# A change to a kernel

A Trainium2 kernel in raw Bass. Each change is traced through the code before it is run; then its result is given, and at the end why.

## The inputs

From the reference program:

~~~python
kernel_name = 'mk_adaln_d1_jaxref_r4_555c22'
~~~

The reference program's inputs, by name, type and shape:

~~~text
L0_attn_x: float32 [4, 512, 512]
L0_attn_Wq: float32 [512, 2048]
L0_attn_bq: float32 [2048]
L0_attn_Wk: float32 [512, 2048]
L0_attn_bk: float32 [2048]
L0_attn_Wv: float32 [512, 2048]
L0_attn_bv: float32 [2048]
L0_attn_Wo: float32 [2048, 512]
L0_attn_bo: float32 [512]
L0_ffn_gate_weight: float32 [8, 512]
L0_ffn_w_gate: float32 [8, 352, 512]
L0_ffn_w_up: float32 [8, 352, 512]
L0_ffn_w_down: float32 [8, 512, 352]
L0_ffn_sw_gate: float32 [704, 512]
L0_ffn_sw_up: float32 [704, 512]
L0_ffn_sw_down: float32 [512, 704]
L0_c: float32 [4, 512]
L0_wmod: float32 [512, 3072]
~~~

## The kernel

This version passes the check below. Parts that the changes do not touch are left out, as marked.

~~~python
from contextlib import ExitStack
import numpy as np
import concourse.bass as bass
from concourse import mybir
F32 = mybir.dt.float32
F32R = mybir.dt.float32r
I32 = mybir.dt.int32
U32 = mybir.dt.uint32
ALU = mybir.AluOpType
ACT = mybir.ActivationFunctionType
AX_X = mybir.AxisListType.X
P = 128
D = 512
DC = D // P
B = 4
T = 512
TT = T // P
NT = B * TT
N = B * T
H = 16
HP = H // 2
# ... lines 22 to 24 left out
E = 8
F = 352
FC = 3
FK = [P, P, F - 2 * P]
NX = E + 2
WG, WU, WD = 0, DC * F, 2 * DC * F
WE = 2 * DC * F + FC * D
# ... lines 32 to 59 left out
PT_AT = [0, T, 2 * T]
PT_BANKS = [4, 5, 0]
S_PARTS = [(0, 1), (2,), (3,)]
# ... lines 63 to 65 left out
PT_LEN = [T, T, 2 * P]
# ... lines 67 to 74 left out
    [("plain", 0), ("plain", 1), 0, ("plain", 2), ("plain", 3)]
    + [v for v in range(1, NV) if UNITS[HALVES[v][0]][0] == "q"])}
# ... lines 77 to 87 stand in the diff
G_SUM, W_SUM, U_SUM, C22, C11, C12, C21 = 1, 2, 3, 4, 5, 6, 7
def sum_count(v, what):
# ... lines 90 to 112 left out
def coefficients():
    e, t, j = np.arange(E), np.arange(NT), np.arange(NSLOT)
    rows = {
# ... lines 116 to 128 left out
def adaln_layer(nc, x, wq, bq, wk, bk, wv, bv, wo, bo, gate_t, wexp, c_t, wmod, ident_in, causal_in,
                tri_in, coef_in, out):
    ctx = ExitStack()
    with ctx:
        def sem(name):
            return ctx.enter_context(nc.semaphore(name))
        def sbuf(scope, name, shape, dt=F32):
            return scope.enter_context(nc.sbuf_tensor(name, shape, dt))
# ... lines 137 to 139 left out
        q_d = dram("q_transposed", (B, H, P, T))
        k_d = dram("keys", (NIT, P, 2, 2, T))
        h_d = dram("h_parts", (2, 2, P, 2, T))
# ... lines 143 to 146 left out
        bank = [ctx.enter_context(nc.psum_tensor(f"bank{i}", [P, T], F32)) for i in range(8)]
        ident = sbuf(ctx, "ident", [P, P])
        causal = sbuf(ctx, "causal", [P, P])
        bq_c = sbuf(ctx, "bq_c", [P, H])
        bk_c = sbuf(ctx, "bk_c", [P, H])
        bv_c = sbuf(ctx, "bv_c", [P, H])
        modc = sbuf(ctx, "modc", [P, 2, DC, B])
        bo_b = sbuf(ctx, "bo_b", [P, D])
        acc = sbuf(ctx, "acc", [P, NT, D])
        mh = sbuf(ctx, "minus_half", [P, TT])
        stat = sbuf(ctx, "stat", [P, TT, 6])
        mv = sbuf(ctx, "mean_var", [P, TT, 2])
        ve = sbuf(ctx, "var_eps", [P, TT])
        rs0 = sbuf(ctx, "rstd_seed", [P, TT])
# ... lines 161 to 166 stand in the diff
            return acc_cols[:, at:at + width].rearrange(f"p ({dims}) -> p {dims}", **sizes)
        stage = [chunks(s * DC * D, "c n", c=DC, n=D) for s in range(3)]
        x_in = chunks(3 * DC * D, "i n", i=TT, n=D)
        w_x = chunks(3 * DC * D, "c n", c=DC, n=D)
        raw = [chunks(k * DC * 2 * P, "c n", c=DC, n=2 * P) for k in range(2)]
        s_raw = chunks(DC * D, "s c n", s=4, c=2, n=P)
        ct = [acc_cols[:, at:at + T] for at in (DC * D + 2 * T, DC * D + 3 * T)]
        e1_s, g_s, w_s, u_s = (acc_cols[:, 2 * DC * D + k * T:2 * DC * D + (k + 1) * T] for k in range(4))
        s12 = ExitStack()
        h_hi = sbuf(s12, "h_hi", [P, B * DC, T], F32R)
        h_lo = sbuf(s12, "h_lo", [P, B * DC, T], F32R)
        s1 = ExitStack()
# ... lines 179 to 181 left out
        t_both = [sbuf(s1, "t_parts0", [P, 12, T], F32R)]
# ... lines 183 to 185 left out
        t_both.append(sbuf(s1, "t_parts1", [P, 12, T], F32R))
        u_hi, u_lo = [], []
        for k in range(2):
            u_hi.append(sbuf(s1, f"unit_hi{k}", [P, 4 * D], F32R))
            u_lo.append(sbuf(s1, f"unit_lo{k}", [P, 4 * D], F32R))
        s1k = ExitStack()
        s1r = ExitStack()
        k_ring = sbuf(s1r, "k_ring", [P, 4, 2, T], F32R)
        s1r.close()
        sbuf(s1k, "k_ring_first", [P, 3, 2, T], F32R)
        mod_a = sbuf(s1k, "mod_a", [B, D])[:, :]
        mod_s = sbuf(s1k, "mod_s", [B, D])[:, :]
        s1k.close()
# ... lines 199 to 212 stand in the diff
                return (h_hi, h_lo)[which][:, (2 * k + 1) * DC:(2 * k + 1) * DC + 2, :]
            at = 6 * which + {3: 0, 4: 2, 2: 4}[j]
# ... lines 215 to 226 left out
        k_even = sbuf(s2, "k_even", [P, 2, 2, T], F32R)
        q_hi = sbuf(s2, "q_hi", [P, 2, T], F32R)
        q_lo = sbuf(s2, "q_lo", [P, 2, T], F32R)
        k_odd = sbuf(s2, "k_odd", [P, 2, 2, T], F32R)
# ... lines 231 to 305 left out
        modw_ld = {0: sem("modw_ld0"), 1: sem("modw_ld1"), 3: sem("modw_ld_later"), 2: sem("modw_ld2")}
        modw_ld[4] = modw_ld[5] = modw_ld[3]
# ... lines 308 to 314 left out
        mod_full = sem("mod_full")
        mod_ev = sem("mod_ev")
        mod_st = sem("mod_st")
        modt_full = sem("modt_full")
        modc_ok = sem("modc_ok")
# ... lines 320 to 334 left out
        t_ok = sem("t_ok")
# ... lines 336 to 339 left out
        q_ev = sem("q_ev")
# ... lines 341 to 354 left out
        acc_ok = sem("acc_ok")
# ... lines 356 to 364 left out
        s_exp = sem("s_exp")
# ... lines 366 to 429 left out
        def wait_apart(eng, *waits):
            waits = [(s, v if isinstance(v, int) else eng.to_reg(v)) for s, v in waits]
            eng.wait_ge(c_ld, 16)
            for s, v in waits:
                eng.wait_ge(s, v)
# ... lines 435 to 440 left out
        def walk_steps(eng, step):
            step(0, 0, True, False)
            with eng.Fori(0, HP - 1) as p:
# ... lines 444 to 458 left out
        k_v = k_d.rearrange("n p k h t -> p n (k h t)")
        def stage1_over(eng):
# ... lines 461 to 467 stand in the diff
        def finished(i):
            return f_ok, i + 1
        @block.sync
        def _(sp):
            sp.dma_start(c_in[:, :, :], c_t.rearrange("(c p) b -> p c b", p=P)).then_inc(c_ld, 16)
            def mod_weights(m, to):
                sp.dma_start(to, wmod_v[:, :, m * D:(m + 1) * D]).then_inc(modw_ld[m], 16)
# ... lines 475 to 478 left out
            mod_weights(0, stage[0])
            for t in range(TT):
                sp.dma_start(x_in[:, t, :], x_t[:, t, :]).then_inc(x0_ld[t], 16)
            mod_weights(1, stage[1])
# ... lines 483 to 488 left out
            mod_weights(3, mod_early[:, 0])
            mod_weights(2, mod_early[:, 1])
            sp.dma_start(xs[1], x_t[:, TT:2 * TT, :]).then_inc(x_ld[0], 16)
            sp.wait_ge(mod_full, 1)
            raw_weights(0)
# ... lines 494 to 503 stand in the diff
                for which, part in enumerate((h_hi, h_lo)):
# ... lines 505 to 508 left out
            def plain(b):
                for j in range(4):
                    sp.wait_ge(q_ev, b * 4 + j + 1)
# ... lines 512 to 514 left out
                if b == 1:
                    store_mod(3)
            def half(v):
                i, s = HALVES[v]
                kind, pair = UNITS[i]
                if v in RAW:
# ... lines 521 to 532 stand in the diff
                                              ((half_ok, sum_count(v, C11)), b0, 0, 0),
# ... lines 534 to 537 left out
                else:
                    kv = K_NO[v]
                    for k, (done, count, b, h) in enumerate(((k22_ok, kv + 1, b1, 1), (kl_ok, 3 * kv + 1, b0, 0),
                                                             (kl_ok, 3 * kv + 2, b1, 0), (kl_ok, 3 * kv + 3, b0, 1))):
                        e = ring_slot(4 * kv + k)
                        sp.wait_ge(done, count)
# ... lines 544 to 549 stand in the diff
                    sp.wait_ge(w_full, 7 * (NV - 2))
# ... lines 551 to 595 left out
            def load_shared(k, at, end):
                src = slice(E * WE + at, E * WE + end)
                for w, wx_d in ((w_hi, wx_hi_d), (w_lo, wx_lo_d)):
                    if k == 0:
                        sp.dma_start(w[:, 0:WUA].bitcast(F32).rearrange("p (c n) -> p c n", c=DC)[:, :, 0:F],
                                     wx_d[:, src].rearrange("p (c n) -> p c n", c=DC)).then_inc(we_ld[k], 16)
                    else:
                        to = slice(at + DC * E, end + DC * E)
                        sp.dma_start(w[:, to].bitcast(F32), wx_d[:, src]).then_inc(we_ld[k], 16)
            def step(p, b, first, last):
                n = p * B + b
                tail = b - 1 if isinstance(p, int) and p == HP - 1 else -1
                if tail == 2:
# ... lines 609 to 620 left out
                if b == 1 and count:
# ... lines 622 to 627 stand in the diff
                        load_xr(tail)
# ... lines 629 to 643 left out
                if not last and tail != 1:
                    sp.wait_ge(q_ok, n * 2 + 4)
# ... lines 646 to 651 stand in the diff
                    sp.wait_ge(h2_st, 16)
                    load_xin(0)
                    load_xr(tail)
                    sp.wait_ge(v_full, NIT * 2)
                    for k in range(2):
# ... lines 657 to 671 stand in the diff
            def load_w(e, s):
# ... lines 673 to 730 left out
            for i, t in enumerate(GATHER):
                sp.wait_ge(*finished(i))
                sp.dma_start(out_t[:, t, :], acc[:, t, :]).then_inc(out_st, 16)
            sp.wait_ge(out_st, 16 * NT)
        @block.gpsimd
        def _(pool):
# ... lines 737 to 741 left out
            def sums(i):
                w, k = raw[i % 2], 4 * i
                pool.wait_ge(raw_ld[i % 2], 16 * (i // 2 + 1))
                pool.wait_ge(*((ul_ok, 2 * i) if i else (mod_full, 2)))
                w11, w12, w21, w22 = (w[:, c:c + 2, h * P:(h + 1) * P] for h in range(2) for c in (0, 2))
                pool.tensor_tensor(s_raw[:, 0], w21, w22, ALU.add).then_inc(sum_ok, 1)
                pool.tensor_tensor(s_raw[:, 2], w11, w21, ALU.subtract).then_inc(sum_ok, 1)
                pool.wait_ge(sum_ok, k + 1)
                pool.tensor_tensor(s_raw[:, 1], s_raw[:, 0], w11, ALU.subtract).then_inc(sum_ok, 1)
                pool.wait_ge(sum_ok, k + 3)
                pool.tensor_tensor(s_raw[:, 3], w12, s_raw[:, 1], ALU.subtract).then_inc(sum_ok, 1)
            seed(0)
# ... lines 754 to 761 stand in the diff
            q_nat_lo = q_lo[:, :, :].rearrange("p h (r j) -> p h r j", j=H)
# ... lines 763 to 769 left out
            def half(v):
                if v in SUMS:
                    sums(SUMS[v])
                if v in K_NO:
# ... lines 774 to 777 left out
                    for k, src in ((1, e1_s), (2, ct[0]), (3, ct[1])):
# ... lines 779 to 781 left out
                        pool.tensor_tensor(ring[e][:, 1, :], src, ring[e][:, 0, :].bitcast(F32),
# ... lines 783 to 791 left out
            def c_pre(b, tiles=range(TT)):
                for t in tiles:
                    a = acc[:, b * TT + t, :]
                    pool.wait_ge(wo_add, (NIT - B + b) * TT + t + 1)
                    pool.tensor_tensor(a, a, mods[:, b, 0, :], ALU.mult).then_inc(x1_scaled, 1)
# ... lines 797 to 803 left out
            def c_rows(b, t):
                row, n = h2[:, t, :], b * TT + t + 1
                pool.wait_ge(c_xa, n)
                pool.tensor_tensor(row, row, mods[:, b, 2, :], ALU.mult).then_inc(c_scaled, 1)
                pool.wait_ge(c_scaled, n)
                pool.tensor_tensor(row, row, mods[:, b, 1, :], ALU.add).then_inc(h2_ok, 1)
            def c_seed_of(b):
# ... lines 811 to 815 left out
                pool.tensor_tensor(nt1[:, :], rs0[:, :], rs0[:, :], ALU.mult).then_inc(c_seed, 1)
                pool.wait_ge(c_seed, b * C_SEED + 2)
                pool.tensor_tensor(nt2[:, :], nt1[:, :], ve[:, :], ALU.mult).then_inc(c_seed, 1)
                pool.wait_ge(c_seed, b * C_SEED + 3)
                pool.tensor_scalar(nt1[:, :], nt2[:, :], -0.5, 1.5, ALU.mult, ALU.add).then_inc(c_seed, 1)
                pool.wait_ge(c_seed, b * C_SEED + 4)
                pool.tensor_tensor(rstd[:, :], nt1[:, :], rs0[:, :], ALU.mult).then_inc(c_seed, 1)
                pool.wait_ge(c_seed, b * C_SEED + 5)
                pool.tensor_tensor(nt2[:, :], mv[:, :, 0], rstd[:, :], ALU.mult).then_inc(c_seed, 1)
                pool.wait_ge(c_seed, b * C_SEED + 6)
                pool.tensor_scalar(nt1[:, :], nt2[:, :], -1.0, None, ALU.mult).then_inc(c_seed, 1)
            def step(p, b, first, last):
# ... lines 828 to 831 left out
                tail = b - 1 if at_end else -1
# ... lines 833 to 839 left out
                def bias_rows(m):
                    for t in range(m * TT, m * TT + TT):
                        pool.tensor_copy(acc[:, t, :], bo_b[:, :]).then_inc(acc_ok, 1)
# ... lines 843 to 850 left out
                if first:
                    split_q(1)
                    pool.wait_ge(kh_ok, 4 * NK)
                    bias_rows(1)
# ... lines 855 to 868 left out
                if tail == 1:
# ... lines 870 to 875 stand in the diff
                    loaded(0)
                    c_pre(0)
                if tail == 1:
# ... lines 879 to 882 left out
                if tail == 2:
# ... lines 884 to 894 left out
            def add_y(t, n, s):
                wait_apart(pool, (y_gb, n + 1))
                pool.tensor_tensor(acc[:, bass.ds(t, 1), :], acc[:, bass.ds(t, 1), :], y_sb[:, s, :].unsqueeze(1),
# ... lines 898 to 932 left out
            def tile_match(c):
                pool.wait_ge(tile_eq_ok, c + 1)
                pool.tensor_tensor(tile_hot[:, c, :, :], tile_eq[:, c, :, :],
                                   cf("token", NT).unsqueeze(2).to_broadcast([P, NT, NOH]),
                                   ALU.mult).then_inc(tile_hot_ok, 1)
# ... lines 938 to 982 left out
        def _(act):
            act.wait_ge(c_ld, 16)
            act.activation(c_silu[:, :, :], c_in[:, :, :], ACT.Silu).then_inc(silu_c, 1)
            for m in range(2):
                act.wait_ge(mod_full, m + 1)
                act.activation(mod_row[m], bank[(6, 0)[m]][0:B, :], ACT.Copy).then_inc(mod_ev, 1)
            def hidden(b, i):
                act.wait_ge(modc_ok, 2)
                if b >= 2:
                    act.wait_ge(t_ok, 4)
                act.wait_ge(tx_full, b * TT + i + 1)
                src = bank[turned_bank(b, i)]
                for c in range(DC):
                    ins = act.activation(hr[:, b % 2, c, i * P:(i + 1) * P], src[:, c * P:(c + 1) * P], ACT.Identity,
                                         bias=modc[:, 0, c, b:b + 1], scale=modc[:, 1, c, b:b + 1])
                ins.then_inc(hf_a, 1)
            def high(b, i):
                act.wait_ge(*hidden_ok(b, i))
                act.activation(h_hi[:, b * DC:(b + 1) * DC, i * P:(i + 1) * P], hr[:, b % 2, :, i * P:(i + 1) * P],
                               ACT.Copy).then_inc(hhi_ok, 1)
            def t_high(k, parts):
                for j in parts:
# ... lines 1005 to 1008 left out
                    act.activation(t_part(j, k, 0), t_raw(j), ACT.Copy).then_inc(t_hi_ok, 1)
            def unit_high(i):
# ... lines 1011 to 1016 left out
                act.activation(nat[0][s], raw[i % 2], ACT.Copy).then_inc(uh_ok, 1)
                act.wait_ge(sum_ok, 4 * i + 4)
                act.activation(s_w[0][s], s_raw, ACT.Copy).then_inc(uh_ok, 1)
# ... lines 1020 to 1028 stand in the diff
            high(0, 1)
            hidden(0, 3)
            high(0, 2)
            high(0, 3)
            act.wait_ge(const_ld, 5 * 16)
            def plain(b):
                for j in range(4):
                    act.wait_ge(q_full, b * 4 + j + 1)
                    if b:
# ... lines 1038 to 1044 stand in the diff
                        act.wait_ge(mod_full, 4)
                        act.activation(mod_raw, bank[7][0:B, :], ACT.Copy)
                        act.activation(mod_row[3], bank[6][0:B, :], ACT.Copy).then_inc(mod_ev, 1)
# ... lines 1048 to 1054 left out
            def bias_rows(b):
                act.activation(acc[:, b * TT:(b + 1) * TT, :], bo_b[:, :].unsqueeze(1).to_broadcast([P, TT, D]),
                               ACT.Copy).then_inc(acc_ok, 1)
            def half(v):
# ... lines 1059 to 1067 left out
                act.activation(e1_s, bank[half_banks(v)[0]][:, :], ACT.Copy).then_inc(e1_ok, 1)
                if v in PREPARE:
# ... lines 1070 to 1082 stand in the diff
                        n = 4 * K_NO[v] + k
                        e = ring_slot(n)
# ... lines 1085 to 1091 stand in the diff
                        act.activation(ring[e][:, 0, :], src, ACT.Copy).then_inc(kh_ok, 1)
            stage1_order(plain, half)
            stage1_over(act)
            def step(p, b, first, last):
                n = p * B + b
                def exps(i, m):
                    h, rows = i // 3, S_PARTS[i % 3]
# ... lines 1099 to 1101 left out
                    for r in rows:
                        at = ROW_AT[r] - ROW_AT[rows[0]]
# ... lines 1104 to 1107 left out
                    ins.then_inc(s_exp, 1)
                def normalise(i, m):
                    h, rows = i // 3, S_PARTS[i % 3]
                    act.wait_ge(inv_ok, m * 6 + (i + 1))
                    for r in rows:
                        part = prob[:, h, ROW_AT[r]:ROW_AT[r] + (r + 1) * P]
                        ins = act.activation(part, part, ACT.Copy, scale=row_inv[:, h, r:r + 1])
                    ins.then_inc(p_ok, 1)
                def v_part(g):
# ... lines 1117 to 1119 left out
                    act.activation(v_hi[:, 2 * g:2 * g + 2, :], bank[g][:, :].rearrange("p (i n) -> p i n", i=2),
                                   ACT.Copy).then_inc(v_hi_ok, 1)
                def pt_part(h, g):
# ... lines 1123 to 1125 left out
                    act.activation(pt_hi[:, h, PT_AT[g]:PT_AT[g] + PT_LEN[g]], bank[PT_BANKS[g]][:, 0:PT_LEN[g]],
                                   ACT.Copy).then_inc(pt_hi_ok, 1)
                def o_part(h):
                    free = [(wo_full, n * TT)] if h == 0 and not first else []
                    wait_apart(act, *free, (o_full, n * 2 + (h + 1)))
# ... lines 1131 to 1196 left out
            def job(n, s, prev, nxt, tile=None, route=False):
                act.wait_ge(gt_full, n + 1)
                if route:
                    act.activation(lg[:, bass.ds(n, 1), :], bank[0][:, F:WGA].unsqueeze(1), ACT.Copy).then_inc(lg_ok, 1)
# ... lines 1201 to 1216 left out
            def y_part(m, s):
# ... lines 1218 to 1220 left out
                act.activation(y_sb[:, s, :], bank[4 + s][:, :], ACT.Copy).then_inc(y_ev, 1)
# ... lines 1222 to 1257 left out
        def _(pe):
            def mm3(dst, terms):
                k, last = 0, 3 * len(terms) - 1
                for sh, sl, mh_, ml in terms:
                    for a, m in ((sh, mh_), (sh, ml), (sl, mh_)):
                        ins = pe.matmul(dst, a, m, start=(k == 0), stop=(k == last))
# ... lines 1264 to 1272 stand in the diff
                    ins = pe.matmul(bank[to][0:B, :], c_silu[:, c, :], w[:, c, :], start=(c == 0), stop=(c == DC - 1))
                ins.then_inc(mod_full, 1)
            def transposes(b, i):
# ... lines 1276 to 1279 left out
                for c in range(DC):
                    dst = bank[turned_bank(b, i)]
                    ins = pe.transpose(dst[:, c * P:(c + 1) * P], xs[b][:, i, c * P:(c + 1) * P], ident[:, :])
                ins.then_inc(tx_full, 1)
            mod_piece(0, stage[0], 6)
            mod_piece(1, stage[1], 0)
            pe.wait_ge(const_ld, 5 * 16)
            transposes(0, 0)
            for m in range(2):
                pe.wait_ge(mod_ev, m + 1)
                for c in range(DC):
                    ins = pe.transpose(bank[7][:, (m * DC + c) * B:(m * DC + c + 1) * B],
                                       mod_row[m][:, c * P:(c + 1) * P], ident[0:B, 0:B])
            ins.then_inc(modt_full, 1)
            for i in range(1, TT):
                transposes(0, i)
# ... lines 1296 to 1303 stand in the diff
                for j in range(4):
                    if PLAIN_FREE[b][j]:
                        pe.wait_ge(*PLAIN_FREE[b][j])
                    mm3(bank[PLAIN_BANKS[b][j]][:, :],
# ... lines 1308 to 1312 left out
                    if (b, j) == (2, 1):
                        pe.wait_ge(*reader(0, 6))
                        for i in range(TT):
                            transposes(3, i)
            def half(v):
                i, s = HALVES[v]
                k = (i + 1) % 2
                to = half_banks(v)
                if v == 0:
                    free = [(mod_ev, 3), (modc_ok, 2)] + [(q_ev, 5 + j) for j in range(4)] + [reader(0, 0)]
                else:
                    free = []
# ... lines 1325 to 1333 stand in the diff
                def sum_w(j):
                    return [[part[k][:, j, c, :] for part in s_w] for c in range(2)]
                def rows(c0):
                    return [(h_hi[:, at + c0 + c, :], h_lo[:, at + c0 + c, :]) for c in range(2)]
                def t_rows(j):
                    hi, lo = (t_part(j, s, which) for which in range(2))
                    return [(hi[:, c, :], lo[:, c, :]) for c in range(2)]
                def product(j, ws, ms):
                    if free[j]:
                        pe.wait_ge(*free[j])
                    q = 0
                    for (a_hi, a_lo), (m_hi, m_lo) in zip(ws, ms):
                        for a, m in ((a_hi, m_hi), (a_hi, m_lo), (a_lo, m_hi)):
                            ins = pe.matmul(bank[to[j]][:, :], a, m, start=q == 0, stop=q == 5)
                            q += 1
                    ins.then_inc(w_full, 1)
                def t_ready(j):
                    if v < 2:
                        pe.wait_ge(t_ok, 4 * s + j)
                pe.wait_ge(ul_ok, 2 * i + 1)
                product(0, plain_w(0, 0), rows(0))
# ... lines 1355 to 1376 stand in the diff
            def out_tile(m, pair, i, after):
                if i == 0:
# ... lines 1379 to 1385 left out
            def step(p, b, first, last):
                n = p * B + b
                def scores(i, m, s):
                    h, rows = i // 3, S_PARTS[i % 3]
# ... lines 1390 to 1394 left out
                    if not (first and m is n):
                        pe.wait_ge(s_exp, m * 6 + (i - 1))
                    elif i in S_AGAIN:
                        pe.wait_ge(s_exp, S_AGAIN[i])
                    for r in rows:
                        w = (r + 1) * P
                        at = ROW_AT[r] - ROW_AT[rows[0]]
                        dst = bank[s_bank(i, first and m is n)][:, at:at + w]
                        for k, (a, key) in enumerate(((q_hi, 0), (q_hi, 1), (q_lo, 0))):
                            ins = pe.matmul(dst, a[:, h, r * P:w], k_both[s][:, key, h, 0:w], start=(k == 0),
                                            stop=(k == 2))
                    ins.then_inc(s_full, 1)
                def values(t):
# ... lines 1408 to 1414 left out
                    rows = slice(t * P, (t + 1) * P)
# ... lines 1416 to 1434 left out
                def weigh(h):
                    if not first:
                        pe.wait_ge(o_ok, n * 2 + (h - 1))
                    for g, blocks in enumerate(PT_GROUPS):
                        pe.wait_ge(pt_ok, n * 6 + (3 * h + g + 1))
                        pe.wait_ge(v_ok, n * 2 + (1 if g == 0 else 2))
                        for k, at in blocks:
# ... lines 1442 to 1444 left out
                            for q, (a, m) in enumerate(((v_hi, pt_hi), (v_hi, pt_lo), (v_lo, pt_hi))):
                                ins = pe.matmul(bank[6 + h][:, k * P:T], a[:, k, vals], m[:, h, cols],
                                                start=(k == 0 and q == 0), stop=(g == 2 and q == 2))
                    ins.then_inc(o_full, 1)
                def project(i):
                    if not first:
                        free = [None, (v_ok, n * 2 + 1), (wo_add, n * TT - 3), (wo_add, n * TT - 2)][i]
                        out_tile(n - 1, p if b > 0 else p - 1, i, free)
# ... lines 1453 to 1470 left out
                project(3)
                scores(5, n, here)
# ... lines 1473 to 1479 stand in the diff
                if not last:
                    scores(0, n + 1, there)
                else:
                    turn_rows(0, 0, loaded(0, 0, False))
# ... lines 1484 to 1489 stand in the diff
                if not (isinstance(n, int) and n == 0):
                    pe.wait_ge(xt_ok, n)
# ... lines 1492 to 1501 left out
            def half(n, s, wofs, which, route):
# ... lines 1503 to 1506 left out
                at = (WG, WUA if route else WU)[which]
# ... lines 1508 to 1524 left out
            def down(m, s, wofs, free, at=WD):
                pe.wait_ge(ht_ok, m + 1)
                if free:
                    pe.wait_ge(*free)
# ... lines 1529 to 1591 left out
            for n in range(NT + 1, R0):
                job(n, n % 2, W1, W1, free=(y_gb, n - 2),
                    amid=(lambda: slot_tokens(TOKENS_AT.index(n))) if n in TOKENS_AT else None)
# ... lines 1595 to 1603 left out
            for r in range(NSLOT):
                n = r + R0
                pe.wait_ge(w_ready, r + 1)
                job(n, r % 2, at[r], at[r - 1] if r else W1, free=(y_gb, n - 2) if r < 3 else (y_ev, r - 2),
                    gathered=r + 1 < NSLOT, ahead=lambda: next_offset(r + 1))
            pe.wait_ge(w_ld[0], 32 * (E // 2 + 1))
            job(Z0, 1, 0, at[NSLOT - 1], free=(y_ev, NSLOT - 2))
            for n in range(Z0 + 1, NJ):
                k = n - Z0
                job(n, n % 2, 0, 0, nxt=n + 1 < NJ, free=(y_ev, NSLOT + k - 2) if k < 3 else (y_gb, R0 + k - 2))
# ... lines 1614 to 1616 left out
        def _(dve):
            dc = [0]
            def link(ins):
                dc[0] += 1
# ... lines 1621 to 1638 stand in the diff
                for i in range(TT):
# ... lines 1640 to 1647 left out
            def normalise(b):
                dve.wait_ge(ln_var, b + 1)
                dve.wait_ge(ln_seed, b + 1)
                seed = ln_rs0[:, b, :]
                link(dve.tensor_tensor(nt1[:, :], seed, seed, ALU.mult))
                link(dve.tensor_tensor(nt2[:, :], nt1[:, :], ln_ve[:, b, :], ALU.mult))
                link(dve.tensor_scalar(nt1[:, :], nt2[:, :], -0.5, 1.5, ALU.mult, ALU.add))
                link(dve.tensor_tensor(rstd[:, :], nt1[:, :], seed, ALU.mult))
                for i in range(TT):
                    dve.tensor_scalar(xs[b][:, i, :], xs[b][:, i, :], ln_mv[:, b, i, 0:1], rstd[:, i:i + 1],
                                      ALU.subtract, ALU.mult).then_inc(xn_ok, 1)
            def hidden(b, i):
                dve.wait_ge(tx_full, b * TT + (i + 1))
                if b >= 2:
                    dve.wait_ge(t_ok, 4)
                src = bank[turned_bank(b, i)]
                for c in range(DC):
                    ins = dve.tensor_scalar(hr[:, b % 2, c, i * P:(i + 1) * P], src[:, c * P:(c + 1) * P],
                                            modc[:, 1, c, b:b + 1], modc[:, 0, c, b:b + 1], ALU.mult, ALU.add)
                ins.then_inc(hf_d, 1)
            def h_low(b, i):
                dve.wait_ge(hhi_ok, b * TT + (i + 1))
                to = (slice(None), slice(b * DC, (b + 1) * DC), slice(i * P, (i + 1) * P))
                dve.tensor_tensor(h_lo[to], hr[:, b % 2, :, i * P:(i + 1) * P], h_hi[to].bitcast(F32), ALU.subtract)\
                    .then_inc(hlo_ok, 1)
# ... lines 1673 to 1682 left out
            def t_low(k, parts):
                for j in parts:
                    dve.wait_ge(t_hi_ok, 4 * k + (2, 3, 4, 1).index(j) + 1)
                    dve.tensor_tensor(t_part(j, k, 1), t_raw(j), t_part(j, k, 0).bitcast(F32),
                                      ALU.subtract).then_inc(t_ok, 1)
# ... lines 1688 to 1696 left out
            normalise(0)
            dve.wait_ge(modt_full, 1)
            cols = modc[:, :, :, :].rearrange("p m c b -> p m (c b)")
            for m in range(2):
                dve.tensor_scalar(cols[:, m, :], bank[7][:, m * DC * B:(m + 1) * DC * B], float(m), None,
                                  ALU.add).then_inc(modc_ok, 1)
            dve.wait_ge(modc_ok, 2)
            hidden(0, 0)
            dve.wait_ge(wq0_hi_ok, 1)
            dve.tensor_tensor(wq0_lo, stage[2], wq0_hi.bitcast(F32), ALU.subtract).then_inc(wq0_ok, 1)
            for i in range(TT):
                h_low(0, i)
            stats(1)
            normalise(1)
            hidden(1, 0)
            hidden(1, 2)
            for i in range(TT):
                h_low(1, i)
            stats(2)
# ... lines 1716 to 1723 stand in the diff
                kind, pair = UNITS[i]
                p1, p6, p7, p5, p2, p3, p4 = (bank[j][:, :] for j in half_banks(v))
                bias = bq_c if kind == "q" else bk_c
                ba, bb = (bias[:, 2 * pair + h:2 * pair + h + 1] for h in range(2))
                if kind == "q":
                    d11, d12, d21, d22 = (q_out[:, k, :] for k in range(4))
                else:
                    d11, d12, d21, d22 = e1_s, ct[0], ct[1], g_s
                def free(slot):
                    if kind == "q":
                        dve.wait_ge(q_st[slot], 16 * Q_NO[v])
                def total(dst, src, bias_, part):
                    dve.scalar_tensor_tensor(out=dst, in0=src, scalar=bias_, in1=part, op0=ALU.add, op1=ALU.add)                        .then_inc(half_ok, 1)
# ... lines 1737 to 1741 left out
                if v == 0:
                    hidden(2, 0)
                dve.wait_ge(half_ok, sum_count(v, G_SUM))
                dve.wait_ge(w_full, 7 * v + 3)
# ... lines 1746 to 1751 stand in the diff
                dve.wait_ge(half_ok, sum_count(v, W_SUM if kind == "q" else U_SUM))
                total(d22, p5, bb, w_s)
# ... lines 1754 to 1760 stand in the diff
                if kind == "k":
# ... lines 1762 to 1766 left out
                free(1)
                if kind == "k" and K_NO[v]:
                    dve.wait_ge(kl_ok, 3 * K_NO[v])
# ... lines 1770 to 1784 stand in the diff
                if v == NV - 2:
# ... lines 1786 to 1789 left out
            def plain(b):
                if b == 2:
                    hidden(3, 0)
                    hidden(3, 2)
                    for i in range(TT):
# ... lines 1795 to 1802 stand in the diff
                if bias is None:
                    dve.tensor_tensor(dst, src, hi.bitcast(F32), ALU.subtract).then_inc(done, 1)
                else:
                    dve.scalar_tensor_tensor(out=dst, in0=src, scalar=bias, in1=hi.bitcast(F32),
                                             op0=ALU.add, op1=ALU.subtract).then_inc(done, 1)
            def step(p, b, first, last):
                n = p * B + b
                def maxima(i, m):
                    h, rows = i // 3, S_PARTS[i % 3]
                    dve.wait_ge(s_full, m * 6 + (i + 1))
                    at_bank = bank[s_bank(i, first and m is n)]
                    if len(rows) == 2:
                        diag = at_bank[:, 0:3 * P].rearrange("p (k n) -> p k n", k=3)[:, 0:3:2, :]
                        mask = causal[:, :].unsqueeze(1).to_broadcast([P, 2, P])
                    else:
                        diag = at_bank[:, rows[0] * P:(rows[0] + 1) * P]
# ... lines 1819 to 1821 left out
                    for r in rows:
                        at = ROW_AT[r] - ROW_AT[rows[0]]
# ... lines 1824 to 1827 left out
                    cols = slice(rows[0], rows[-1] + 1)
                    dve.tensor_scalar(neg_max[:, h, cols], row_max[:, h, cols], -SCALE, None,
                                      ALU.mult).then_inc(s_neg, 1)
                def invert(i, m):
                    h, rows = i // 3, S_PARTS[i % 3]
                    dve.wait_ge(s_exp, m * 6 + (i + 1))
# ... lines 1834 to 1889 left out
                for g in range(3):
# ... lines 1891 to 1896 stand in the diff
                    c_moments(0)
# ... lines 1898 to 1904 left out
                o_part(1)
# ... lines 1906 to 1912 stand in the diff
                src = bank[out_banks(m)[i]]
                dve.tensor_tensor(acc[:, t, :], acc[:, t, :], src[:, :], ALU.add).then_inc(wo_add, 1)
            def c_stats(b, t):
                dve.wait_ge(x1_ok, b + 1)
                dve.bn_stats(stat[:, t, :], acc[:, b * TT + t, :]).then_inc(c_stat, 1)
# ... lines 1918 to 1942 left out
            def y_part(m, s, b):
# ... lines 1944 to 1946 left out
                dve.tensor_tensor(y_sb[:, s, :].unsqueeze(1), bank[4 + s][:, :].unsqueeze(1),
                                  gb_row(b), ALU.mult).then_inc(y_gb, 1)
            def job(n, s, prev, nxt, b_prev=None, after_xt=None, after_mid=None, after_ht=None):
# ... lines 1950 to 1957 left out
                dve.tensor_tensor(h_mid[:, s, :], gate_s[:, s, :], bank[1][:, 0:F], ALU.mult).then_inc(mid_ok, 1)
# ... lines 1959 to 2144 left out
            def finish_tile(i):
# ... lines 2146 to 2148 left out
                dve.tensor_tensor(acc[:, t, :], acc[:, t, :], a, ALU.add).then_inc(f_ok, 1)
# ... lines 2150 to 2169 left out
            dve.tensor_tensor(acc[:, NT - 1, :], acc[:, NT - 1, :], a, ALU.add).then_inc(f_ok, 1)
def _experts(w_gate, w_up, w_down, sw_gate, sw_up, sw_down):
    out = np.zeros((P, NX, WE), w_gate.dtype)
    for e in range(NX):
# ... lines 2174 to 2180 left out
        rows = np.zeros((FC * P, D), d.dtype)
# ... lines 2182 to 2211 left out
~~~

## The check

Each version is built for the chip and then run in the instruction-level simulator with its race detector on. The run must end, and the outputs must be finite and agree with the reference within bounds. A version can fail by a data race, a semaphore race, a deadlock, NaN or inf, wrong values, a read of memory that it has not written, or a refusal by the build. The simulator fills memory that was never written with NaN and refuses most reads of bytes that still belong to an earlier tile.

## Change 1, to the kernel above

~~~diff
--- before.py
+++ after.py
@@ -77,11 +77,12 @@
 PREPARE = {1: 1, **{2 * i: i + 1 for i in range(1, NU - 1)}}
 SUMS = {2 * i - 3: i for i in range(2, NU)}
 RAW = {2 * (i - 2): i for i in range(2, NU)}
-MOD_AFTER = {4: 2, 8: 4, 12: 5}
-MOD_ORDER = [0, 1, 3, 2, 4, 5]
+MOD_AFTER = {2: 2, 3: 5}
+MOD_ORDER = [0, 1, 3, 2, 5, 4]
+MOD_EV = {0: 1, 1: 2, 3: 3, "raw5": 4, 2: 5, 5: 6, 4: 7}
 MOD_DONE = 20
 assert MOD_DONE in K_NO and MOD_DONE > max(MOD_AFTER) + 2
-PLAIN_BANKS = [[0, 1, 2, 3], [0, 1, 2, 3], [7, 0, 1, 2], [3, 6, 7, 0]]
+PLAIN_BANKS = [[0, 1, 2, 3], [0, 1, 2, 3], [0, 1, 2, 7], [3, 6, 7, 0]]
 BANK_SEQ = [1, 2, 4, 5, 3, 6, 7, 0]
 def half_banks(v):
     return [6, 7, 0, 1, 2, 3, 6] if v == 0 else [BANK_SEQ[(7 * (v - 1) + k) % 8] for k in range(7)]
@@ -161,6 +162,7 @@
         nt1 = sbuf(ctx, "newton1", [P, TT])
         nt2 = sbuf(ctx, "newton2", [P, TT])
         rstd = sbuf(ctx, "rstd", [P, TT])
+        c_silu = sbuf(ctx, "c_silu", [P, DC, B])
         acc_cols = acc[:, :, :].rearrange("p t d -> p (t d)")
         def chunks(at, dims, **sizes):
             width = int(np.prod(list(sizes.values())))
@@ -199,14 +201,15 @@
         hr = sbuf(s1, "h_raw", [P, 2, DC, T])
         q_out = sbuf(s1, "q_out", [P, 4, T])
         c_in = sbuf(s1, "c_in", [P, DC, B])
-        c_silu = sbuf(s1, "c_silu", [P, DC, B])
         ln_mv = sbuf(s1, "ln_mean_var", [P, B, TT, 2])
         ln_ve = sbuf(s1, "ln_var_eps", [P, B, TT])
         ln_rs0 = sbuf(s1, "ln_rstd_seed", [P, B, TT])
         mod_raw = sbuf(s1, "mod_raw", [B, D])[:, :]
         s1.close()
         ring = [k_ring[:, e] for e in range(4)]
-        mod_row = {0: q_out[0:B, 2, :], 1: q_out[0:B, 3, :], 3: ct[0][0:B, :], 2: mod_a, 4: mod_a, 5: mod_a}
+        mod_row = {0: q_out[0:B, 2, :], 1: q_out[0:B, 3, :], 3: ct[0][0:B, :], 2: mod_a, 5: mod_a,
+                   4: acc[0:B, NT - TT, :]}
+        mod_raw5 = w_x[0:B, 0, :]
         xs = [x_in] + [x_later[:, b] for b in range(B - 1)]
         def t_part(j, k, which):
             if j == 1:
@@ -461,7 +464,7 @@
             eng.wait_ge(w_full, 7 * NV)
             eng.wait_ge(half_ok, sum_count(NV - 1, C21))
             eng.wait_ge(k22_ok, NK)
-            eng.wait_ge(mod_ev, 6)
+            eng.wait_ge(mod_ev, MOD_EV[5])
         def reader(v, k):
             return ((e1_ok, v + 1) if k == 0 else
                     (half_ok, sum_count(v, (None, G_SUM, W_SUM, C22, C11, C12, C21)[k])))
@@ -494,10 +497,12 @@
             sp.dma_start(xs[2], x_t[:, 2 * TT:3 * TT, :]).then_inc(x_ld[1], 16)
             sp.dma_start(xs[3], x_t[:, 3 * TT:4 * TT, :]).then_inc(x_ld[2], 16)
             raw_weights(1)
+            sp.wait_ge(mod_full, 4)
+            mod_weights(5, w_x)
             def store_q(b, j, s):
                 sp.dma_start(q_v[:, b, j, :], q_out[:, s, :]).then_inc(q_st[s], 16)
             def store_mod(m):
-                sp.wait_ge(mod_ev, MOD_ORDER.index(m) + 1)
+                sp.wait_ge(mod_ev, MOD_EV[m])
                 sp.dma_start(mod_d[:, m * D:(m + 1) * D], mod_row[m]).then_inc(mod_st, 16)
             def store_h(k):
                 sp.wait_ge(hlo_ok, 2 * TT * (k + 1))
@@ -521,12 +526,9 @@
                     sp.wait_ge(ul_ok, 2 * (RAW[v] - 2) + 1)
                     sp.wait_ge(sum_ok, 4 * (RAW[v] - 1))
                     raw_weights(RAW[v])
-                if v - 2 in MOD_AFTER:
-                    m = MOD_AFTER[v - 2]
-                    store_mod(m)
-                    if m < 5:
-                        sp.wait_ge(mod_full, MOD_ORDER.index(m) + 1)
-                        mod_weights(MOD_ORDER[MOD_ORDER.index(m) + 1], w_x)
+                if v == 4:
+                    sp.wait_ge(mod_ev, MOD_EV[5])
+                    mod_weights(4, w_x)
                 b0, b1 = 2 * s, 2 * s + 1
                 if kind == "q":
                     for ready, b, h, slot in (((half_ok, sum_count(v, C22)), b1, 1, 3),
@@ -544,6 +546,8 @@
                         sp.dma_start(k_d[pair * B + b, :, :, h, :], ring[e].bitcast(F32)).then_inc(k_st[e], 16)
                         if v == NV - 1 and k == 0:
                             first_loads()
+                if v in MOD_AFTER:
+                    store_mod(MOD_AFTER[v])
                 if v == 3:
                     sp.dma_start(bo_b[:, :], bo.to_broadcast([P, D])).then_inc(bo_ld, 16)
                 if v == NV - 3:
@@ -622,6 +626,8 @@
                     for q in range(2):
                         sp.wait_ge(ch_ok, p * 18 + (at + q - 1))
                         load_chunk(q)
+                if tail == 0:
+                    sp.wait_ge(mod_st, 4 * 16)
                 if tail >= 0:
                     load_mods(tail)
                     if not last:
@@ -646,6 +652,8 @@
                     load_q(p if b < B - 2 else p + 1, (b + 2) % B)
                 for q in range(2, count):
                     chunk(q)
+                if first:
+                    store_mod(4)
                 if last:
                     sp.wait_ge(v_full, (NIT - 1) * 2)
                     store_h2(0, 0, 1)
@@ -657,15 +665,14 @@
                         sp.wait_ge(ch_st[k], 16 * NCH)
                     load_shared(0, WG, WU)
                     store_h2(0, 1, 2)
-                    load_shared(1, WU, WD)
                     sp.wait_ge(h2_st, 32)
                     load_xin(1)
+                    load_shared(1, WU, WD)
                     load_shared(2, WD, WE)
                     store_h2(0, 2, TT)
                     sp.wait_ge(h2_st, 48)
                     load_xin(2)
                     load_xin(3)
-            sp.wait_ge(mod_st, 4 * 16)
             walk_steps(sp, step)
             load_mods(3)
             load_xr(3)
@@ -754,8 +761,8 @@
             pool.wait_ge(wq0_ld, 16)
             pool.tensor_copy(wq0_hi, stage[2]).then_inc(wq0_hi_ok, 1)
             seed(1)
+            sums(0)
             seed(2)
-            sums(0)
             sums(1)
             seed(3)
             q_nat_hi = q_hi[:, :, :].rearrange("p h (r j) -> p h r j", j=H)
@@ -870,6 +877,8 @@
                     c_seed_of(0)
                 if first:
                     bias_rows(2)
+                    pool.wait_ge(mod_st, 4 * 16)
+                    bias_rows(3)
                 for q in range(2, count):
                     chunk(q)
                 if tail == 0:
@@ -1020,9 +1029,10 @@
             def batch(b):
                 hidden(b, 1)
                 high(b, 0)
+                high(b, 1)
                 hidden(b, 3)
-                for i in range(1, TT):
-                    high(b, i)
+                high(b, 2)
+                high(b, 3)
             hidden(0, 1)
             high(0, 0)
             hidden(0, 2)
@@ -1038,7 +1048,7 @@
                         act.wait_ge(q_st[j], 16 * Q_NO["plain", b])
                     act.activation(q_out[:, j, :], bank[PLAIN_BANKS[b][j]][:, :], ACT.Identity,
                                    bias=bq_c[:, j:j + 1]).then_inc(q_ev, 1)
-                    if b == 0 and j == 2:
+                    if b == 0 and j == 1:
                         batch(1)
                     if b == 0 and j == 3:
                         unit_high(0)
@@ -1070,13 +1080,13 @@
                     unit_high(PREPARE[v])
                 if v == 0:
                     batch(2)
+                    act.wait_ge(mod_full, MOD_ORDER.index(5) + 1)
+                    act.activation(mod_raw5, bank[7][0:B, :], ACT.Copy).then_inc(mod_ev, 1)
                 if v == NV - 3:
                     act.wait_ge(bo_ld, 16)
                     act.wait_ge(ul_ok, 2 * NU)
                     bias_rows(0)
                 if v == NV - 2:
-                    act.wait_ge(mod_full, 6)
-                    bias_rows(3)
                     act.activation(ln_rs0[:, 0, 0:1], ident[:, 0:1], ACT.Exp)
                 if kind == "k":
                     for k, (done, src) in enumerate(((C22, g_s), (C11, e1_s), (C12, ct[0]), (C21, ct[1]))):
@@ -1085,7 +1095,7 @@
                         if ring_uses(e, n):
                             act.wait_ge(k_st[e], 16 * ring_uses(e, n))
                         elif e == 3:
-                            act.wait_ge(mod_st, 4 * 16)
+                            act.wait_ge(mod_st, 3 * 16)
                         elif n == 0:
                             act.wait_ge(t_ok, 8)
                         act.wait_ge(half_ok, sum_count(v, done))
@@ -1264,9 +1274,9 @@
                         k += 1
                 return ins
             pe.wait_ge(silu_c, 1)
-            MOD_FREE = {3: (mod_ev, 1), 2: (modc_ok, 2), 4: (mod_ev, 4), 5: (mod_ev, 5)}
+            MOD_FREE = {3: (mod_ev, 1), 2: (modc_ok, 2), 5: reader(0, 1), 4: (s_exp, 3)}
             def mod_piece(m, w, to):
-                pe.wait_ge(modw_ld[m], {4: 32, 5: 48}.get(m, 16))
+                pe.wait_ge(modw_ld[m], {5: 32, 4: 48}.get(m, 16))
                 if m in MOD_FREE:
                     pe.wait_ge(*MOD_FREE[m])
                 for c in range(DC):
@@ -1296,8 +1306,8 @@
             mod_piece(3, mod_early[:, 0], 6)
             mod_piece(2, mod_early[:, 1], 7)
             PLAIN_FREE = [[None] * 4, [(q_ev, j + 1) for j in range(4)],
-                          [reader(0, 1), reader(0, 2), reader(0, 3), reader(0, 4)],
-                          [reader(0, 5), reader(0, 6), (q_ev, 9), (q_ev, 10)]]
+                          [reader(0, 2), reader(0, 3), reader(0, 4), (mod_ev, MOD_EV["raw5"])],
+                          [reader(0, 5), reader(0, 6), (q_ev, 12), (q_ev, 9)]]
             def plain(b):
                 pe.wait_ge(hlo_ok, b * TT + TT)
                 pe.wait_ge(wq0_ok, 1)
@@ -1325,9 +1335,7 @@
                     for j in range(7):
                         m = 7 * (v - 1) + j - 8
                         free.append(reader(m // 7 + 1, m % 7) if m >= 0 else
-                                    [(q_ev, 11), (q_ev, 12), None, None, (q_ev, 13), (q_ev, 14), (q_ev, 15), (q_ev, 16)][m])
-                if v - 1 in MOD_AFTER and MOD_AFTER[v - 1] != 2:
-                    free[5] = (mod_ev, MOD_ORDER.index(MOD_AFTER[v - 1]) + 1)
+                                    [(q_ev, 10), (q_ev, 11), None, None, (q_ev, 13), (q_ev, 14), (q_ev, 15), (q_ev, 16)][m])
                 at = 2 * s * DC
                 def plain_w(c0, h):
                     return [[part[k][:, c0 + c, h * P:(h + 1) * P] for part in nat] for c in range(2)]
@@ -1355,22 +1363,22 @@
                 pe.wait_ge(ul_ok, 2 * i + 2)
                 t_ready(1)
                 product(1, sum_w(1), t_rows(2))
+                t_ready(2)
+                product(2, sum_w(2), t_rows(3))
+                t_ready(4 if s else 3)
+                product(3, sum_w(0), t_rows(1))
+                product(4, plain_w(2, 0), rows(2))
                 if v == 0:
                     transposes(2, 0)
                     transposes(2, 1)
-                t_ready(2)
-                product(2, sum_w(2), t_rows(3))
-                t_ready(4)
-                product(3, sum_w(0), t_rows(1))
+                product(5, sum_w(3), rows(DC + 2))
                 if v == 0:
                     transposes(2, 2)
                     transposes(2, 3)
-                product(4, plain_w(2, 0), rows(2))
-                product(5, sum_w(3), rows(DC + 2))
+                t_ready(4)
                 product(6, plain_w(2, 1), t_rows(4))
-                if v in MOD_AFTER and MOD_AFTER[v] != 2:
-                    pe.wait_ge(*reader(v, 4))
-                    mod_piece(MOD_AFTER[v], w_x, half_banks(v + 1)[5])
+                if v == 0:
+                    mod_piece(5, w_x, 7)
             stage1_order(plain, half)
             assert half_banks(NV - 1) == [7, 0, 1, 2, 4, 5, 3]
             pe.wait_ge(half_ok, sum_count(NV - 1, W_SUM))
@@ -1473,7 +1481,9 @@
                 if first:
                     values(3)
                 turn(0)
-                if not first:
+                if first:
+                    mod_piece(4, w_x, 7)
+                else:
                     values(2)
                     values(3)
                 turn(1)
@@ -1484,6 +1494,8 @@
                 weigh(0)
                 if not last:
                     scores(1, n + 1, there)
+                if first:
+                    pe.wait_ge(mod_ev, MOD_EV[4])
                 weigh(1)
             def turn_rows(n, s, rows_in):
                 pe.wait_ge(*rows_in)
@@ -1621,18 +1633,14 @@
                 ins.then_inc(dchain, 1)
                 dve.wait_ge(dchain, dc[0])
             def mod_piece(m, src):
-                dst = mod_row[m]
-                dve.wait_ge(mod_full, MOD_ORDER.index(m) + 1)
+                dve.wait_ge(mod_ev, MOD_EV["raw5"])
                 dve.wait_ge(mod_st, 16 * (MOD_ORDER.index(m) - 2))
-                if m == 4:
-                    dve.tensor_scalar(dst, src, 1.0, None, ALU.add).then_inc(mod_ev, 1)
-                else:
-                    link(dve.tensor_scalar(mod_a, src, -1.0, None, ALU.mult))
-                    link(dve.tensor_tensor(mod_a, mod_a, src, ALU.max))
-                    link(dve.tensor_scalar(mod_a, mod_a, 0.25, None, ALU.max))
-                    link(dve.tensor_scalar(mod_s, src, 0.0, 2.0, ALU.is_ge, ALU.mult))
-                    dve.scalar_tensor_tensor(out=dst, in0=mod_s, scalar=-1.0, in1=mod_a,
-                                             op0=ALU.add, op1=ALU.mult).then_inc(mod_ev, 1)
+                link(dve.tensor_scalar(mod_a, src, -1.0, None, ALU.mult))
+                link(dve.tensor_tensor(mod_a, mod_a, src, ALU.max))
+                link(dve.tensor_scalar(mod_a, mod_a, 0.25, None, ALU.max))
+                link(dve.tensor_scalar(mod_s, src, 0.0, 2.0, ALU.is_ge, ALU.mult))
+                dve.scalar_tensor_tensor(out=mod_row[m], in0=mod_s, scalar=-1.0, in1=mod_a,
+                                         op0=ALU.add, op1=ALU.mult).then_inc(mod_ev, 1)
             def stats(b):
                 if b:
                     dve.wait_ge(x_ld[b - 1], 16)
@@ -1716,8 +1724,6 @@
             t_sums(0)
             unit_low(0)
             sums_low(0)
-            t_low(0, (2, 3, 4))
-            normalise(2)
             dve.wait_ge(const_ld, 5 * 16)
             def half(v):
                 i, s = HALVES[v]
@@ -1746,6 +1752,8 @@
                 dve.tensor_tensor(w_s, p7, g_s, ALU.add).then_inc(half_ok, 1)
                 if v in PREPARE:
                     unit_low(PREPARE[v])
+                if v == 0:
+                    hidden(2, 2)
                 dve.wait_ge(w_full, 7 * v + 4)
                 dve.tensor_tensor(u_s, p5, g_s, ALU.add).then_inc(half_ok, 1)
                 free(3)
@@ -1754,7 +1762,8 @@
                 if v in PREPARE:
                     sums_low(PREPARE[v])
                 if v == 0:
-                    hidden(2, 2)
+                    for j in range(TT):
+                        h_low(2, j)
                 free(0)
                 dve.wait_ge(w_full, 7 * v + 5)
                 total(d11, p2, ba, e1_s)
@@ -1770,15 +1779,12 @@
                 dve.wait_ge(half_ok, sum_count(v, U_SUM))
                 dve.wait_ge(w_full, 7 * v + 6)
                 total(d12, p3, ba, u_s)
-                if v == 0:
-                    for j in range(TT):
-                        h_low(2, j)
                 free(2)
                 dve.wait_ge(w_full, 7 * v + 7)
                 total(d21, p4, bb, w_s)
                 if v in MOD_AFTER:
                     m = MOD_AFTER[v]
-                    mod_piece(m, mod_raw if m == 2 else bank[half_banks(v + 1)[5]][0:B, :])
+                    mod_piece(m, mod_raw if m == 2 else mod_raw5)
                 if v == 0:
                     stats(3)
                     normalise(3)
@@ -1795,8 +1801,12 @@
                         h_low(3, i)
                     t_sums(1)
                     t_low(1, (2, 3, 4))
-                if b % 2:
-                    t_low(b // 2, (1,))
+                if b == 1:
+                    t_low(0, (2, 3, 1))
+                    normalise(2)
+                    t_low(0, (4,))
+                if b == 3:
+                    t_low(1, (1,))
             stage1_order(plain, half)
             stage1_over(dve)
             def low(dst, src, hi, bias, done):
@@ -1891,6 +1901,9 @@
                     pt_part(1, g)
                 if not last:
                     maxima(0, n + 1)
+                if first:
+                    dve.wait_ge(mod_full, MOD_ORDER.index(4) + 1)
+                    dve.tensor_scalar(mod_row[4], bank[7][0:B, :], 1.0, None, ALU.add).then_inc(mod_ev, 1)
                 if norm2:
                     c_stats(0, 2)
                     c_stats(0, 3)
@@ -1906,7 +1919,7 @@
                 if not last:
                     invert(0, n + 1)
                 if b == 1:
-                    dve.wait_ge(acc_ok, 2 + 2 * TT)
+                    dve.wait_ge(acc_ok, 1 + 3 * TT)
             def add_out(m, b, i):
                 dve.wait_ge(wo_full, m * TT + (i + 1))
                 t = b * TT + i
~~~

### Trace

1. Hunks in order.
- Tables: `MOD_AFTER` {2:2, 3:5}, `MOD_ORDER` [0,1,3,2,5,4], new `MOD_EV`, `PLAIN_BANKS[2]` [0,1,2,7].
- `c_silu` moves from `s1` to `ctx`; `mod_row[4]` becomes acc tile 12; new `mod_raw5` in `w_x`.
- `stage1_over`: `mod_ev` 6.
- sync: mod 5 weights load early, mod 4 at v==4; stores at v=2, v=3 and the first step; the `mod_st` wait moves to tail 0; `load_shared(1)` moves after `load_xin(1)`.
- gpsimd: `sums(0)` before `seed(2)`; `bias_rows(3)` in the first step.
- scalar: `batch` order, `batch(1)` at j==1, `mod_raw5` evacuation, `bias_rows(3)` removed, ring wait 48.
- tensor: `MOD_FREE`, `PLAIN_FREE`, `free`, product/transpose order in half 0, `mod_piece(5)` in half 0, `mod_piece(4)` in the first step.
- vector: `mod_piece`, `t_low` order, `normalise(2)`, `hidden(2,2)`, `h_low(2)`, `mod_row[4]` write, `acc_ok` 13.

2. Does `mod_ev` have one order? Scalar gives 1, 2 (rows 0, 1), 3 (row 3) and 4 (raw5 in half 0). Vector's `mod_piece` first waits `mod_ev` 4, then gives 5 at v=2 and 6 at v=3; 7 comes from vector in the first step. Each value has one producer, matching `MOD_EV`. `mod_full` runs 0,1,3,2,5,4 in tensor order, so 5 is count 5 and 4 is count 6, as `MOD_ORDER.index(m) + 1` gives.

3. Can the shared `modw_ld` semaphore be met by the wrong load? Order is 3 (16), 5 (32), 4 (48). Load 5 is issued after `mod_full` 4, hence after load 3 was consumed. Load 4 is issued after `mod_ev` 6, hence after piece 5 was consumed. The Trainium skill's DMA page warns that two DMAs in flight sharing one semaphore can satisfy a wait early; here never two are in flight. `{5: 32, 4: 48}` agrees.

4. Same question for `mod_st`. Store 2 follows `mod_ev` 5, which vector gave after `mod_st` 16 (store 3). Store 5 follows `mod_ev` 6, given after `mod_st` 32, which also protects `mod_a`. Scalar's wait of 48 for ring entry 3 covers store 5, the last reader of `mod_a`. Store 4 waits for `mod_ev` 7, after stage 1 is over on every engine that calls `stage1_over`. The gpsimd wait of 64 and the tail-0 wait of 64 see all four.

5. Who holds `w_x`? It starts at column 6144, the same as `x_in`, and is acc tiles 12 to 15. Load 5 waits `mod_full` 4; pieces 3 and 2 follow `transposes(0, i)` on the tensor queue, and the skill's TensorE page says matmuls start and complete in program order, so `x_in` is finished. `mod_raw5` overwrites chunk 0 after `mod_full` 5, when piece 5 has read it. Vector reads it at v=3; load 4 waits `mod_ev` 6. Vector writes tile 12 after `mod_full` 6, and gpsimd overwrites only after `mod_st` 64. Closed by `pool.wait_ge(mod_st, 4 * 16)`.

6. Was `c_silu` at risk? Piece 4 now runs in stage 2, after `s1.close()`. Its move to `ctx` keeps the bytes live; growth is 4*4*4 = 64 bytes per partition. The total cannot be formed.

7. PSUM banks. `half_banks(0)` = [6,7,0,1,2,3,6]. Plain 2 takes 0,1,2,7: readers (0,2), (0,3), (0,4) and `mod_ev` 4 for bank 7, which held product 1 and then piece 5. Piece 5 waits `reader(0, 1)`, the reader of bank 7. Plain 3 takes 3,6,7,0: readers (0,5), (0,6), `q_ev` 12 (bank 7, plain 2 j=3) and `q_ev` 9 (bank 0). Half 1 takes [1,2,4,5,3,6,7]: `q_ev` 10, 11, none, none, 13, 14, 15; half 2 begins with bank 0 on 16. All agree. Banks 4 and 5 carry no wait, but `plain(3)` waits `hlo_ok` 16, so all hidden rows have been read.

8. Do `transposes(3)` share bank 7 with plain 2? `turned_bank` is left out. They are issued after plain 2 j=1 and its bank 7 now comes after them at j=3, where earlier it preceded them at j=0. The earlier order carried no printed `q_ev` 9 wait before the transposes, which suggests bank 7 is not theirs. Unproved, low risk.

9. `t_ok` numbering. Vector makes parts 2,3,1,4 for k=0, so counts 1,2,3,4. Tensor uses t_rows(2) at 1, t_rows(3) at 2, t_rows(1) at `4 if s else 3` = 3, t_rows(4) at 4. For s=1 the order is 2,3,4,1 and both last waits are 8. `t_low(0,(2,3,1))` waits `t_hi_ok` 1, 2, 4; part 4 at 3 is already met. `hidden(2, ..)` waits 4, after the last `t_low` of `hr`.

10. Deadlock in half 0? Tensor: products 0 to 4, transposes (2,0),(2,1), product 5, (2,2),(2,3), product 6, piece 5. Products 0 to 5 need only earlier `q_ev`, `mod_ev` 3, `ul_ok` and `t_ok`. Vector's `hidden(2,0)` waits `tx_full` 9 and `hidden(2,2)` waits 11; neither transposes nor product 5 need a later vector result than `hidden(2,0)`, with the hidden lines of `transposes` aside. Scalar's `batch(2)` does hidden (2,1), highs 0 and 1, hidden (2,3), highs 2 and 3; high 2 needs vector's `hidden(2,2)`, which precedes `h_low(2)`. Vector's `h_low(2, 3)` then needs high 3, reached. Product 6 needs `e1_ok` 1, given before `batch(2)`. Piece 5 needs G_SUM, long done. No cycle.

11. `batch(1)` at j==1: plain 0's products have no bank waits (`[None] * 4`), so these need nothing from scalar's `plain`, and scalar may likely block for the transposes safely. `sums(0)` earlier needs `raw_ld` and `mod_full` 2 only; `s_raw` replaces stage[1] after piece 1.

12. First step. Tensor: `turn(0)`, piece 4 into bank 7 after `s_exp` 3, `turn(1)`, scores of n+1, `weigh(0)`, wait `mod_ev` 7, `weigh(1)` into bank 7. Vector: pt parts, `maxima(0, n+1)`, wait `mod_full` 6, write. Vector's wait is met before tensor blocks, so that pair closes. sync then stores; gpsimd waits.

13. Does gpsimd hold something the others need first? `maxima(0, n+1)` needs the next q split, which gpsimd makes; sync also waits `q_ok` 4 before `store_mod(4)`. That split must precede the new `mod_st` wait. The likely place is lines 843 to 850 and the `split_q(1)` printed behind them, before it; nearly all printed code after it is under tail conditions. Likewise sync's `chunk(q)` precedes `store_mod(4)` while gpsimd's chunks of `range(2, count)` follow its wait; whether the first step has any of these cannot be seen. These lines are left out, so the point rests on inference.

14. Does `s_exp` 3 free bank 7? `s_bank` for the first step is left out. Scores of n+1 in the steady form are issued around weigh without any wait tying them to banks 6 and 7, so they avoid bank 7. Whether scores 3 to 5 of the first step reuse it cannot be seen.

15. `acc_ok`: scalar gives 1, gpsimd 3*4 = 12, total 13 = `1 + 3 * TT`. `bias_rows(3)` has `bo_b` loaded long before. `load_shared(1)` only moves later, with its own `we_ld`.

16. Weighing: every printed count, bank and slot agrees. The riskiest new access is piece 4's stay in `w_x` and bank 7 during the first step, closed by `mod_st` 64 and `mod_ev` 7; what remains are the unseen first-step bank and the place of gpsimd's split. The forecast is a pass, with a deadlock or bank race as the alternative.

Verdict before the run: it passes the check (chance of passing: 75 in 100).

### Result

The version passed the check. It also gave the right result on a Trainium2 chip.

## Why change 1 passed

A near version failed with a data race:

~~~text
RaceCondition: Single-core race (core 0)
WRITE(h_raw) without proper synchronization with prior op WRITE(mod_raw5) which is Activation instruction #61, but this WRITE is only synchronized with Activation instructions through #60.
Prior Instruction I-3394 : ACT Activation wait:S[mod_full]>=5 out=[dt.float32@mod_raw5_set:[[512, 4], [1, 512]]] in=[dt.float32@bank7_set:[[512, 4], [1, 512]], 0, 1, 0] func=ActivationFunctionType.Copy  update:S[mod_ev]++1
[cut]
~~~

From that version to this one:

~~~diff
--- before.py
+++ after.py
@@ -195,7 +195,5 @@
         k_ring = sbuf(s1r, "k_ring", [P, 4, 2, T], F32R)
         s1r.close()
-        sbuf(s1k, "k_ring_first", [P, 2, 2, T], F32R)
-        mod_raw5 = sbuf(s1k, "mod_raw5", [B, D])[:, :]
-        sbuf(s1k, "k_ring_rest", [P, T])
+        sbuf(s1k, "k_ring_first", [P, 3, 2, T], F32R)
         mod_a = sbuf(s1k, "mod_a", [B, D])[:, :]
         mod_s = sbuf(s1k, "mod_s", [B, D])[:, :]
@@ -212,4 +210,5 @@
         mod_row = {0: q_out[0:B, 2, :], 1: q_out[0:B, 3, :], 3: ct[0][0:B, :], 2: mod_a, 5: mod_a,
                    4: acc[0:B, NT - TT, :]}
+        mod_raw5 = w_x[0:B, 0, :]
         xs = [x_in] + [x_later[:, b] for b in range(B - 1)]
         def t_part(j, k, which):
@@ -528,6 +527,6 @@
                     sp.wait_ge(sum_ok, 4 * (RAW[v] - 1))
                     raw_weights(RAW[v])
-                if v == 2:
-                    sp.wait_ge(mod_full, MOD_ORDER.index(5) + 1)
+                if v == 4:
+                    sp.wait_ge(mod_ev, MOD_EV[5])
                     mod_weights(4, w_x)
                 b0, b1 = 2 * s, 2 * s + 1
~~~

`mod_raw5` could most easily have broken by its place in SBUF. It is written in half 0 and read by vector's `mod_piece(5)` only at v=3, with `plain(2)` and `plain(3)` between.

In the near version it followed `k_ring_first`, [P, 2, 2, T], so it began 2048 elements into `s1k`. `hr` is allocated after `s1k.close()` over the same bytes. `hr[:, 1]` also begins at 2048, so `mod_raw5` lay on `hr[:, 1, 0, :]`.

In vector's `plain(2)`, `hidden(3, 0)` writes that half. Vector's scalar knowledge came from `h_low(2, 3)`, which waits for the highs of `batch(2)`. The `mod_raw5` copy is the next scalar instruction, matching "#60" against "#61". The message names no writing engine, so this pair is likely. The transposes behind `hidden(3, 0)` also precede plain 2's `mod_ev` 4 wait.

Now `mod_raw5 = w_x[0:B, 0, :]` leaves `hr`. Scalar's `mod_full` 5 wait follows piece 5's read of `w_x`, and `sp.wait_ge(mod_ev, MOD_EV[5])` holds load 4 until vector has read the copy. With the old `mod_full` 5 wait, load 4 could overwrite it (not run).

The rule is from the message and code: a write over aliased bytes that another engine accessed needs a wait covering that last access.

The trace in hindsight. The forecast was right. Step 5 decided it: it follows `w_x` from load 5 through `mod_raw5` to load 4, which it finds held by `mod_ev` 6, and on to the `mod_st` 64 wait. It did not look at the alternative place under `hr`.

Step 10 is false in "need only earlier `q_ev`, `mod_ev` 3, `ul_ok` and `t_ok`": product 1 also waits `(modc_ok, 2)`. Step 11 is false in "needs `raw_ld` and `mod_full` 2 only": `sums(0)` also waits its own `sum_ok` 1 and 3. Neither alters the verdict.

Steps 8, 13 and 14 rested on left-out lines: `turned_bank`, gpsimd's split and `s_bank`. The simulator pass shows that none of them raced or hung there; the correct chip run agrees, without ruling out a rare race.

To carry over. When a value is parked in memory that closed scopes share, list every later writer of those bytes, and check that each one is held until both the parking write and the value's last read are complete.
